# Recurrent, MLP, routed low-rank FFN and biased attention layers in sequence

A Trainium2 kernel in raw Bass, and a series of changes to it. Each change is traced through the code, then its result is given.

Every engine runs its own instruction stream with a loop `Fori(0, NB)` over two batches of 1024 tokens, and hand-written semaphores order the engines. PE fills the eight PSUM banks job by job, ACT and DVE empty them into SBUF, and `at(b, s, k)` turns a count within a batch into an absolute count by adding `b * PER_BATCH[s]` and, for four semaphores, a credit that a nop pays before the loop. In the attention part banks 0 to 3 form a ring of two slots for score maxima, bias and output transposes, banks 4 and 5 hold scores, and banks 6 and 7 gather the weighted values. The sync engine loads the weights, passes the split queries and keys through a DRAM scratch and stores `x` to `out`. GPSIMD loads `x0`, raises variances to the power -0.5 and builds `z` and the bias table `varying`.

## The inputs

The reference program's inputs, by name, type and shape:

~~~text
L0_attn_a_x: float32 [2, 1024, 128]
L0_attn_a_ln1_w: float32 [128]
L0_attn_a_ln2_w: float32 [128]
L0_attn_a_w_in: float32 [256, 128]
L0_attn_a_w_gate: float32 [256, 128]
L0_attn_a_a_param: float32 [256]
L0_attn_a_w_a: float32 [256, 256]
L0_attn_a_w_out: float32 [128, 256]
L0_attn_a_w_mlp_gate: float32 [512, 128]
L0_attn_a_w_mlp_up: float32 [512, 128]
L0_attn_a_w_mlp_down: float32 [128, 512]
L0_attn_b_Wq: float32 [128, 128]
L0_attn_b_Wk: float32 [128, 128]
L0_attn_b_Wv: float32 [128, 128]
L0_attn_b_rel_bias_table: float32 [511, 16]
L0_attn_b_ln_gamma: float32 [128]
L0_attn_b_ln_beta: float32 [128]
L0_ffn_wi: float32 [512, 128]
L0_ffn_bi: float32 [512]
L0_ffn_wo: float32 [128, 512]
L0_ffn_bo: float32 [128]
L0_ffn_lora_A: float32 [8, 16, 128]
L0_ffn_lora_B: float32 [8, 512, 16]
L0_ffn_gate_w: float32 [8, 128]
L0_ffn_gate_b: float32 [8]
~~~

## The kernel

This version passes the check below. Parts that the changes do not touch are left out, as marked.

~~~python
import numpy as np
import concourse.bass as bass
from concourse import mybir
from contextlib import ExitStack
FP32 = mybir.dt.float32
BF16 = mybir.dt.bfloat16
ALU = mybir.AluOpType
ACT = mybir.ActivationFunctionType
AXX = mybir.AxisListType.X
P = 128
NB = 2
S = 1024
NT = S // P
HALF = S // 2
TH = NT // 2
REC = 2
FC = 4
NE, RANK = 8, 16
UW = P + NE
NH, HD = 16, 8
GH = 4
NG = NH // GH
NPART = 3
STACK = NPART * NPART * HD
DEPTH = STACK + NPART
NBUF = 3
VW = 32
BIASW = 512
LAST = 510
LN_EPS, RMS_EPS = 1e-5, 1e-6
ONE_PAIR = float(np.array([0x3F803F80], np.uint32).view(np.float32)[0])
ARENA = 22 * S // 2
SCALE = float(P) ** -0.5
UNDERFLOW = -87.336544
N_CONSTS = 6 + NE
N_REC, N_MLP, N_FFN0, N_ATTN, N_OUT, N_FFN1 = range(6)
TRANSPOSED = {N_REC: 0, N_MLP: 1, N_FFN0: 2, N_ATTN: 3, N_FFN1: 4}
# ... lines 38 to 72 left out
JOBS = all_jobs()
NJOBS = len(JOBS)
INDEX = {name: i for i, (name, _, _) in enumerate(JOBS)}
BANK = {name: bank for name, bank, _ in JOBS}
N_EMPTIED = {e: sum(c == e for _, _, c in JOBS) for e in ("act", "dve")}
EMPTYING = {name: (c, sum(x[2] == c for x in JOBS[: i + 1])) for i, (name, _, c) in enumerate(JOBS)}
BEFORE = {name: ([None] + [n for n, k, _ in JOBS[:i] if k == bank])[-1] for i, (name, bank, _) in enumerate(JOBS)}
STEPS = NT * 2
MAXES = GH * NT
FAST = 13
def ring_items(g, s):
    items = []
    if s == 2 and g > 0:
        items += [("otr", g - 1), ("btr", g - 1)]
    if g + 1 < NG:
        items += [("max", g + 1, n) for n in range(MAXES * s // FAST, MAXES * (s + 1) // FAST) if n < MAXES]
    if s == FAST and g + 1 < NG:
        items.append(("mtr", g + 1))
    if s == FAST + 1:
        items.append(("bias", g))
    return items
RING = [("max", 0, n) for n in range(MAXES)] + [("mtr", 0)]
# ... lines 95 to 98 left out
SLOT = {item: i for i, item in enumerate(RING)}
NRING = len(RING)
def build(nc, x_in, out, w, tab):
    ctx = ExitStack()
    with ctx:
        def sb(name, shape, dt=FP32):
            return ctx.enter_context(nc.sbuf_tensor(name, shape, dt))
        def sem(name):
            return ctx.enter_context(nc.semaphore(name))
# ... lines 108 to 150 left out
        def carve(*shapes):
            at_, tiles_ = 0, []
            for shape in shapes:
                size = 1
                for n in shape:
                    size *= n
                assert at_ + size <= ARENA
                flat = arena[:, at_:at_ + size]
                axes = " ".join(f"a{i}" for i in range(len(shape)))
                tiles_.append(flat.rearrange(f"p ({axes}) -> p {axes}", **{f"a{i}": n for i, n in enumerate(shape)}) if len(shape) > 1 else flat)
                at_ += size
            return tiles_
# ... lines 163 to 189 left out
        cs = sb("cs", [P, P])
        negmax = sb("negmax", [P, 2, GH * NT])
        nm_rest = sb("nm_rest", [GH * NT, P])
        nm_part = sb("nm_part", [GH * NT, 2, NPART, P], BF16)
        rl = sb("rl", [P, NT, GH])
        scratch = nc.dram_tensor("qk_scratch", (2, NPART, P, S), BF16, kind="Internal").ap()
        banks = ctx.enter_context(nc.psum_tensor("banks", [P, 8, HALF], FP32))
        def ring(item):
            return banks[:, 2 * (SLOT[item] % 2):2 * (SLOT[item] % 2) + 2, :]
        def score_bank(n):
            return banks[:, 4 + n % 2, :]
        def pv_bank(q):
            return banks[:, 6 + q, :]
        w_rec, w_mlp, w_ffn, w_att, w_bias = (sem(n) for n in ("w_rec", "w_mlp", "w_ffn", "w_att", "w_bias"))
        k_ones = sem("k_ones")
        zeroed, consts, bo2_ready = sem("zeroed"), sem("consts"), sem("bo2_ready")
        x_loaded, x0_used, stored = sem("x_loaded"), sem("x0_used"), sem("stored")
        z_ready, varying_ready = sem("z_ready"), sem("varying_ready")
        filled, act_emptied, dve_emptied = sem("filled"), sem("act_emptied"), sem("dve_emptied")
        stats_ready, rstd_ready, norm_ready = sem("stats_ready"), sem("rstd_ready"), sem("norm_ready")
        one_minus_sq, root_ready, y_ready = sem("one_minus_sq"), sem("root_ready"), sem("y_ready")
# ... lines 211 to 216 left out
        negmax_split = sem("negmax_split")
        negmax_loaded = [sem(f"negmax_loaded{i}") for i in range(NG)]
        scores_filled, exp_done, pv_done, pv_out = sem("scores_filled"), sem("exp_done"), sem("pv_done"), sem("pv_out")
        bias_out = sem("bias_out")
        n_exp = NG * STEPS * GH
        PER_BATCH = {
            filled: NJOBS, act_emptied: N_EMPTIED["act"], dve_emptied: N_EMPTIED["dve"],
            stats_ready: 12, rstd_ready: 12, norm_ready: 10, one_minus_sq: REC, root_ready: REC, y_ready: REC,
            gate_sig: 2 * FC, logits_ready: 2, exps_ready: 2, second_ready: 2, exp2_ready: 2,
            u_masked: 8, h_ready: 4 * FC, qk_high: 4, qk_mid: 4, qk_low: 4,
            ring_filled: NRING, ring_emptied: NRING, negmax_split: NG,
            scores_filled: n_exp, exp_done: n_exp, pv_done: NG * STEPS, pv_out: 2 * NG, bias_out: NG,
            x0_used: 1, stored: 32, z_ready: 1, varying_ready: NG,
        }
        CREDIT = {act_emptied: 1, dve_emptied: 1, x0_used: 1, stored: 16}
        def at(b, s, k):
            return b * PER_BATCH[s] + k + CREDIT.get(s, 0)
        def emptied(b, name):
            engine, k = EMPTYING[name]
            s = act_emptied if engine == "act" else dve_emptied
            return s, at(b, s, k)
        block = ctx.enter_context(nc.Block())
        @block.sync
        def _(sp):
            for dst, src in ((ln1_w[:], w["ln1_w"]), (w_inT[:], w["w_inT"]), (w_gateT[:], w["w_gateT"]),
                             (w_aT[:], w["w_aT"].rearrange("(k p) n -> p k n", p=P)), (a_param[:], w["a_param"]),
                             (w_outT[:], w["w_outT"].rearrange("(k p) n -> p k n", p=P))):
                sp.dma_start(dst, src).then_inc(w_rec, 16)
            for dst, src in ((ln2_w[:], w["ln2_w"]), (mgT[:], w["mgT"]), (muT[:], w["muT"]),
                             (mdT[:], w["mdT"].rearrange("(k p) n -> p k n", p=P))):
                sp.dma_start(dst, src).then_inc(w_mlp, 16)
            for dst, src in ((wiT[:], w["wiT"]), (bi[:], w["bi"]), (woT[:], w["woT"].rearrange("(k p) n -> p k n", p=P)),
                             (bo[:], w["bo"]), (agT[:], w["agT"]), (bT[:], w["bT"]),
                             (gate_b[:], w["gate_b"].broadcast_to([P, NE]))):
                sp.dma_start(dst, src).then_inc(w_ffn, 16)
            for dst, src in ((wqkvT[:], w["wqkvT"].rearrange("(k p) n -> p k n", p=P)),
                             (gamma[:], w["gamma"].broadcast_to([P, P])), (beta[:], w["beta"].broadcast_to([P, P]))):
                sp.dma_start(dst, src).then_inc(w_att, 16)
            sp.dma_start(master[:], bass.AP(tensor=tab.tensor, offset=0, ap=[[1, P], [tab.shape[1], NH], [1, BIASW]])).then_inc(w_bias, 16)
            sp.dma_start(t_last[:], w["t_last"].broadcast_to([P, NH])).then_inc(w_bias, 16)
            def load_products(b, g):
                heads = slice(g * GH * HD, (g + 1) * GH * HD)
                for i in range(NPART):
                    for j in range(NPART):
                        rows = slice((i * NPART + j) * HD, (i * NPART + j + 1) * HD)
                        sp.dma_start(qs[rows, g % NBUF, :, :], scratch[0, i, heads, :].rearrange("(h d) t -> d h t", d=HD)).then_inc(qk_loaded[g % NBUF], 16)
                        sp.dma_start(ks[rows, g % NBUF, :, :], scratch[1, j, heads, :].rearrange("(h d) t -> d h t", d=HD)).then_inc(qk_loaded[g % NBUF], 16)
            def load_negmax(b, g):
                sp.wait_ge(negmax_split, at(b, negmax_split, g + 1))
                for i in range(NPART):
                    sp.dma_start(qs[STACK + i:STACK + i + 1, g % NBUF, :, :].rearrange("o h (t q) -> o (h t) q", q=P),
                                 nm_part[:, g % 2, i, :]).then_inc(negmax_loaded[g], 16)
            sp.wait_ge(k_ones, 1)
            sp.nop().then_inc(stored, CREDIT[stored])
            with sp.Fori(0, NB) as b:
                for k in range(4):
                    which, h = k // 2, k % 2
                    sp.wait_ge(qk_low, at(b, qk_low, k + 1))
                    sp.dma_start(scratch[which, :, :, h * HALF:(h + 1) * HALF].rearrange("n p t -> p n t"),
                                 qk_part[:, which, :, h * HALF:(h + 1) * HALF]).then_inc(qk_stored, 16)
                sp.wait_ge(qk_stored, b * 64 + 64)
                for g in range(NBUF):
                    load_products(b, g)
                for g in range(NG):
                    load_negmax(b, g)
                    if g >= 1 and g - 1 + NBUF < NG:
                        sp.wait_ge(scores_filled, at(b, scores_filled, g * STEPS * GH))
                        load_products(b, g - 1 + NBUF)
                for h in range(2):
                    sp.wait_ge(*emptied(b, f"R1.{h}"))
                    sp.dma_start(out[b].rearrange("(t p) d -> p t d", p=P)[:, h * TH:(h + 1) * TH, :],
                                 x[:, h * TH:(h + 1) * TH, :]).then_inc(stored, 16)
            sp.wait_ge(stored, at(NB - 1, stored, 32))
        @block.gpsimd
        def _(pool):
            pool.memset(ident[:], 0.0).then_inc(zeroed, 1)
            pool.memset(vp[:], 0.0).then_inc(zeroed, 1)
            pool.memset(neghalf[:], -0.5).then_inc(consts, 1)
            pool.memset(ones[:], 1.0).then_inc(consts, 1)
            pool.memset(tiny[:], 1e-8).then_inc(consts, 1)
            pool.memset(one_pair[:], ONE_PAIR).then_inc(consts, 1)
            for e in range(NE):
                pool.memset(rank_of[:, e:e + 1], float(NE - e)).then_inc(consts, 1)
            pool.wait_ge(zeroed, 2)
            pool.affine_select(out=ident[:], in_=ident[:], compare_op=ALU.not_equal, fill=1.0, base=0,
                               pattern=[[-1, P]], channel_multiplier=1).then_inc(consts, 1)
            pool.memset(vp[:, :, :, HD:HD + 1], 1.0).then_inc(consts, 1)
            pool.wait_ge(consts, N_CONSTS)
            def rstds(b, n):
                for h in range(2):
                    pool.wait_ge(stats_ready, at(b, stats_ready, 2 * n + h + 1))
                    pool.tensor_tensor(rstd[:, h, :], veps[:, h, :], neghalf[:], ALU.pow).then_inc(rstd_ready, 1)
            with pool.Fori(0, NB) as b:
                pool.wait_ge(x0_used, at(b, x0_used, 0))
                pool.dma_start(x0[:], x_in[b].rearrange("(t p) d -> p t d", p=P)).then_inc(x_loaded, 16)
                rstds(b, N_REC)
                pool.wait_ge(rstd_ready, at(b, rstd_ready, 2))
                pool.tensor_tensor(mr[:].rearrange("p (h t) -> p h t", h=2), mv[:, :, 0].rearrange("p (h t) -> p h t", h=2), rstd[:, :, 0:TH], ALU.mult)
                pool.drain()
                for t in range(NT):
                    last = pool.tensor_scalar(z[:, t, :], x0[:, t, :], rstd[:, t // TH, t % TH:t % TH + 1], mr[:, t:t + 1], ALU.mult, ALU.subtract)
                last.then_inc(z_ready, 1)
                for n in (N_MLP, N_FFN0, N_ATTN):
                    rstds(b, n)
                pool.wait_ge(w_bias, 32)
                for g in range(NG):
                    if g:
                        pool.wait_ge(ring_filled, at(b, ring_filled, SLOT["bias", g - 1] + 1))
                    pool.tensor_tensor(varying[:], master[:, g * GH:(g + 1) * GH, ::-1], t_last[:, g * GH:(g + 1) * GH].unsqueeze(2).broadcast_to([P, GH, BIASW]),
                                       ALU.subtract).then_inc(varying_ready, 1)
                for n in (N_OUT, N_FFN1):
                    rstds(b, n)
        @block.scalar
        def _(act):
            def take(b, name, dst, func=ACT.Identity, signal=None, **kw):
                act.wait_ge(filled, at(b, filled, INDEX[name] + 1))
                act.activation(dst, banks[:, BANK[name], :], func, **kw).then_inc(signal or act_emptied, 1)
            def half(tile, h):
                return tile[:, h * HALF:(h + 1) * HALF]
            def ffn(b, f):
                for h in range(2):
                    take(b, f"T{f}.{h}", half(hT, h))
# ... lines 339 to 345 left out
                    for c in range(FC):
                        if h:
                            act.wait_ge(h_ready, at(b, h_ready, 2 * FC * f + c + 1))
                        take(b, f"HA{f}.{h}.{c}", h0[:, c, :], ACT.Relu, bias=bi[:, c:c + 1])
                for h in range(2):
                    take(b, f"O{f}.{h}", half(oT, h), bias=bo2[:])
            act.wait_ge(consts, N_CONSTS)
            act.activation(ks[64:96].rearrange("p n h t -> p (n h t)").bitcast(FP32), one_pair[64:96].broadcast_to([32, NBUF * GH * S // 2]), ACT.Copy).then_inc(k_ones, 1)
            act.wait_ge(w_rec, 16 * 6)
            act.wait_ge(w_mlp, 16 * 4)
            act.wait_ge(w_ffn, 16 * 7)
            act.wait_ge(bo2_ready, 1)
            act.nop().then_inc(act_emptied, CREDIT[act_emptied])
            with act.Fori(0, NB) as b:
                for h in range(2):
                    take(b, f"Trec.{h}", half(hT, h), scale=ln1_w[:])
                for h in range(2):
                    for c in range(REC):
                        take(b, f"XI.{h}.{c}", half(xinT[:, c, :], h))
                for h in range(2):
                    for c in range(REC):
                        take(b, f"G.{h}.{c}", half(gT[:, c, :], h), ACT.Sigmoid)
                for c in range(REC):
                    for h in range(2):
                        take(b, f"A.{h}.{c}", half(aT[:, c, :], h), ACT.Sigmoid, bias=a_param[:, c:c + 1])
# ... lines 371 to 387 left out
                def mid(k):
                    act.wait_ge(*emptied(b, f"QK.{k // 2}.{k % 2}"))
                    act.activation(half(qk_part[:, k // 2, 1, :], k % 2), half(qk_rest[:, k // 2, :], k % 2), ACT.Copy).then_inc(qk_mid, 1)
# ... lines 391 to 395 left out
                def take_pv(g, q):
                    act.wait_ge(pv_done, at(b, pv_done, g * STEPS + STEPS - 1 + q))
                    if q == 0 and g:
                        act.wait_ge(ring_filled, at(b, ring_filled, SLOT["otr", g - 1] + 1))
                    act.activation(half(pvT, q), pv_bank(q), ACT.Copy).then_inc(pv_out, 1)
                for g in range(NG):
                    for s in range(STEPS):
# ... lines 403 to 416 left out
        def _(dve):
            def bank(name, width=HALF):
                return banks[:, BANK[name], 0:width]
            def wait_filled(b, name):
                dve.wait_ge(filled, at(b, filled, INDEX[name] + 1))
            def tiles(h):
                return slice(h * TH, (h + 1) * TH)
            def stats_half(b, n, src, h):
                for t in range(h * TH, (h + 1) * TH):
                    dve.bn_stats(stats[:, t, :], src[:, t, :])
                dve.drain()
                for t in range(h * TH, (h + 1) * TH):
                    dve.bn_aggr(mv[:, t, :], stats[:, t, :])
                dve.drain()
                mean, var = mv[:, tiles(h), 0], mv[:, tiles(h), 1]
                if n == N_MLP:
                    dve.tensor_tensor(msq[:, tiles(h)], mean, mean, ALU.mult)
                    dve.drain()
                    dve.scalar_tensor_tensor(out=veps[:, h, 0:TH], in0=var, scalar=RMS_EPS, in1=msq[:, tiles(h)],
                                             op0=ALU.add, op1=ALU.add).then_inc(stats_ready, 1)
                elif n == N_REC:
                    dve.tensor_scalar(veps[:, h, 0:TH], var, LN_EPS, None, ALU.add)
                    dve.tensor_scalar(veps[:, h, TH:2 * TH], var, 1.0 + RMS_EPS, RMS_EPS * LN_EPS, ALU.mult, ALU.add).then_inc(stats_ready, 1)
                    dve.drain()
                else:
                    dve.tensor_scalar(veps[:, h, 0:TH], var, LN_EPS, None, ALU.add).then_inc(stats_ready, 1)
            def normed_half(b, n, src, h):
                dve.wait_ge(rstd_ready, at(b, rstd_ready, 2 * n + h + 1))
                for t in range(h * TH, (h + 1) * TH):
                    r = rstd[:, h, t % TH:t % TH + 1] if n != N_REC else rstd[:, h, TH + t % TH:TH + t % TH + 1]
                    if n == N_MLP:
                        last = dve.tensor_scalar(nt[:, t, :], src[:, t, :], r, None, ALU.mult)
                    else:
                        last = dve.tensor_scalar(nt[:, t, :], src[:, t, :], mv[:, t, 0:1], r, ALU.subtract, ALU.mult)
                if n in TRANSPOSED:
                    last.then_inc(norm_ready, 1)
            def norm(b, n, src):
                for h in range(2):
                    stats_half(b, n, src, h)
                for h in range(2):
                    normed_half(b, n, src, h)
            def per_tile(v):
                return v[:].unsqueeze(2).broadcast_to([P, NT, NE])
            ranks = rank_of[:].unsqueeze(1).broadcast_to([P, NT, NE])
            def first_of(scores, top, k, pick):
                dve.tensor_tensor(key[:], scores[:], top, ALU.is_equal)
                dve.drain()
                dve.tensor_tensor(key[:], key[:], ranks, ALU.mult)
                dve.drain()
                dve.tensor_reduce(k[:], key[:], axis=AXX, op=ALU.max)
                dve.drain()
                dve.tensor_tensor(pick[:], ranks, per_tile(k), ALU.is_equal)
                dve.drain()
            def ffn(b, f):
# ... lines 471 to 481 left out
                dve.drain()
                dve.tensor_scalar(ls[:], ls[:], UNDERFLOW, None, ALU.max).then_inc(logits_ready, 1)
                dve.drain()
                first_of(ls, per_tile(zero_t), k1, pick0)
                dve.scalar_tensor_tensor(out=ls2[:].rearrange("p t e -> p (t e)"), in0=pick0[:].rearrange("p t e -> p (t e)"), scalar=-1e30,
                                         in1=ls[:].rearrange("p t e -> p (t e)"), op0=ALU.mult, op1=ALU.add)
                dve.drain()
                dve.tensor_reduce(m2[:], ls2[:], axis=AXX, op=ALU.max).then_inc(second_ready, 1)
                dve.drain()
                first_of(ls2, per_tile(m2), k2, pick1)
                dve.tensor_tensor(pickd[:], pick1[:], pick0[:], ALU.subtract)
                dve.drain()
                for j in range(NT // 2):
                    u = bank(f"U{f}.{j}", 2 * UW).rearrange("p (t c) -> p t c", c=UW)[:, :, 0:P].rearrange("p t (e r) -> p t e r", r=RANK)
                    for k, pick in enumerate((pick0, pickd)):
                        last = dve.tensor_tensor(um[:, k, 2 * j:2 * j + 2, :].rearrange("p t (e r) -> p t e r", r=RANK), u,
                                                 pick[:, 2 * j:2 * j + 2, :].unsqueeze(3).broadcast_to([P, 2, NE, RANK]), ALU.mult)
                    last.then_inc(dve_emptied, 1)
                dve.wait_ge(exps_ready, at(b, exps_ready, f + 1))
                dve.tensor_reduce(esum[:], ex[:], axis=AXX, op=ALU.add)
# ... lines 502 to 504 left out
                dve.wait_ge(exp2_ready, at(b, exp2_ready, f + 1))
                dve.scalar_tensor_tensor(out=val[:], in0=e2[:], scalar=1.0, in1=ersum[:], op0=ALU.add, op1=ALU.mult)
                for h in range(2):
                    for c in range(FC):
                        wait_filled(b, f"HB{f}.{h}.{c}")
                        dve.tensor_scalar(h1[:, c % 2, :], bank(f"HB{f}.{h}.{c}"), bi[:, c:c + 1], 0.0, ALU.add, ALU.max).then_inc(dve_emptied, 1)
                        dve.wait_ge(*emptied(b, f"HB{f}.{h}.{c}"))
                        dve.tensor_tensor(hs[:, c, h * HALF:(h + 1) * HALF], h1[:, c % 2, :], h0[:, c, :], ALU.add).then_inc(h_ready, 1)
                for h in range(2):
                    wait_filled(b, f"R{f}.{h}")
                    for t in range(h * TH, (h + 1) * TH):
                        last = dve.scalar_tensor_tensor(out=x[:, t, :], in0=bank(f"R{f}.{h}")[:, (t % TH) * P:(t % TH + 1) * P], scalar=val[:, t:t + 1],
                                                        in1=x[:, t, :], op0=ALU.mult, op1=ALU.add)
                    last.then_inc(dve_emptied, 1)
            dve.memset(zero_t[:], 0.0)
            dve.wait_ge(w_ffn, 16 * 7)
            dve.wait_ge(w_att, 16 * 3)
            dve.wait_ge(w_bias, 32)
            dve.wait_ge(consts, N_CONSTS)
            dve.tensor_scalar(bo2[:], bo[:], 2.0, None, ALU.mult).then_inc(bo2_ready, 1)
            dve.nop().then_inc(dve_emptied, CREDIT[dve_emptied])
            dve.nop().then_inc(x0_used, CREDIT[x0_used])
            with dve.Fori(0, NB) as b:
                dve.wait_ge(x_loaded, b * 16 + 16)
                norm(b, N_REC, x0)
                for c in range(REC):
                    dve.wait_ge(*emptied(b, f"A.1.{c}"))
                    dve.tensor_tensor(sT[:, c, :], aT[:, c, :], aT[:, c, :], ALU.mult)
                    dve.drain()
                    dve.tensor_scalar(sT[:, c, :], sT[:, c, :], -1.0, 1.0, ALU.mult, ALU.add).then_inc(one_minus_sq, 1)
                for c in range(REC):
                    dve.wait_ge(root_ready, at(b, root_ready, c + 1))
                    dve.tensor_tensor(sT[:, c, :], sT[:, c, :], xinT[:, c, :], ALU.mult)
                    dve.drain()
                    dve.tensor_tensor_scan(yT[:, c, :], aT[:, c, :], sT[:, c, :], 0.0, ALU.mult, ALU.add)
                    dve.drain()
                    dve.tensor_tensor(yT[:, c, :], yT[:, c, :], gT[:, c, :], ALU.mult).then_inc(y_ready, 1)
                dve.wait_ge(z_ready, at(b, z_ready, 1))
                for h in range(2):
                    wait_filled(b, f"Rrec.{h}")
                    dve.tensor_tensor(x1[:, tiles(h), :], z[:, tiles(h), :], bank(f"Rrec.{h}").rearrange("p (t d) -> p t d", d=P), ALU.add).then_inc(dve_emptied, 1)
                    dve.drain()
                    stats_half(b, N_MLP, x1, h)
                for h in range(2):
                    normed_half(b, N_MLP, x1, h)
                dve.wait_ge(stored, at(b, stored, 0))
                dve.tensor_tensor(x[:], x0[:], x1[:], ALU.add).then_inc(x0_used, 1)
                for h in range(2):
                    for c in range(FC):
                        k = h * FC + c
                        dve.wait_ge(gate_sig, at(b, gate_sig, k + 1))
                        dve.tensor_tensor(sgu[:, k % 2, :], sg[:, k % 2, :], bank(f"MG.{h}.{c}"), ALU.mult).then_inc(dve_emptied, 1)
                        wait_filled(b, f"MU.{h}.{c}")
                        dve.wait_ge(*emptied(b, f"MG.{h}.{c}"))
                        dve.tensor_tensor(m_T[:, c, h * HALF:(h + 1) * HALF], sgu[:, k % 2, :], bank(f"MU.{h}.{c}"), ALU.mult).then_inc(dve_emptied, 1)
                for h in range(2):
                    wait_filled(b, f"Rmlp.{h}")
                    dve.tensor_tensor(x[:, tiles(h), :], x[:, tiles(h), :], bank(f"Rmlp.{h}").rearrange("p (t d) -> p t d", d=P), ALU.add).then_inc(dve_emptied, 1)
                ffn(b, 0)
                dve.drain()
                norm(b, N_ATTN, x)
                def part_of(k, i):
                    return qk_part[:, k // 2, i, (k % 2) * HALF:(k % 2 + 1) * HALF]
                def rest_of(k):
                    return qk_rest[:, k // 2, (k % 2) * HALF:(k % 2 + 1) * HALF]
                def low(k):
                    dve.wait_ge(qk_mid, at(b, qk_mid, k + 1))
                    dve.tensor_tensor(part_of(k, 2), rest_of(k), part_of(k, 1), ALU.subtract).then_inc(qk_low, 1)
                for k in range(4):
                    dve.wait_ge(qk_high, at(b, qk_high, k + 1))
                    dve.tensor_tensor(rest_of(k), bank(f"QK.{k // 2}.{k % 2}"), part_of(k, 0), ALU.subtract).then_inc(dve_emptied, 1)
                    if k:
                        low(k - 1)
                low(3)
                for h in range(2):
                    wait_filled(b, f"V.{h}")
                    dve.tensor_copy(vp[:, tiles(h), :, 0:HD], bank(f"V.{h}").rearrange("p (t h d) -> p t h d", h=NH, d=HD)).then_inc(dve_emptied, 1)
                wait_filled(b, "CS")
                dve.tensor_tensor(cs[:].rearrange("p (h d) -> p h d", d=HD), bank("CS", P).rearrange("p (h d) -> p h d", d=HD),
                                  t_last[:].unsqueeze(2).broadcast_to([P, NH, HD]), ALU.mult).then_inc(dve_emptied, 1)
                for n, item in enumerate(RING):
                    kind, g = item[0], item[1]
# ... lines 587 to 592 left out
                    elif kind == "mtr":
                        rows = slot[0:GH * NT, 0, 0:P]
                        dve.tensor_copy(nm_part[:, g % 2, 0, :], rows)
                        dve.drain()
                        dve.tensor_tensor(nm_rest[:], rows, nm_part[:, g % 2, 0, :], ALU.subtract).then_inc(ring_emptied, 1)
                        dve.drain()
                        dve.tensor_copy(nm_part[:, g % 2, 1, :], nm_rest[:])
                        dve.drain()
                        dve.tensor_tensor(nm_part[:, g % 2, 2, :], nm_rest[:], nm_part[:, g % 2, 1, :], ALU.subtract).then_inc(negmax_split, 1)
                    elif kind == "bias":
                        dve.tensor_copy(biasT[:], slot[:, 0, :]).then_inc(ring_emptied, 1)
                    elif kind == "otr":
# ... lines 605 to 607 left out
                        dve.tensor_tensor(o_tok[:, :, heads].rearrange("p t (g d) -> p t g d", d=HD), o[:, :, :, 0:HD],
                                          rl[:].unsqueeze(3).broadcast_to([P, NT, GH, HD]), ALU.mult).then_inc(ring_emptied, 1)
                        dve.drain()
                    elif kind == "btr":
# ... lines 612 to 625 left out
        def _(pe):
            def begin(b, name):
                if BEFORE[name]:
                    pe.wait_ge(*emptied(b, BEFORE[name]))
                else:
                    pe.wait_ge(act_emptied, at(b, act_emptied, 0))
                    pe.wait_ge(dve_emptied, at(b, dve_emptied, 0))
            def dense(b, name, terms, start=True, stop=True):
                begin(b, name)
                for i, (lhsT, rhs) in enumerate(terms):
                    last = pe.matmul(banks[:, BANK[name], :], lhsT, rhs, start=start and i == 0, stop=stop and i == len(terms) - 1)
                last.then_inc(filled, 1)
            def flip(b, name, blocks):
                begin(b, name)
                for i, src in enumerate(blocks):
                    last = pe.transpose(banks[:, BANK[name], i * P:(i + 1) * P], src, ident[:])
                last.then_inc(filled, 1)
            def half(tile, h):
                return tile[:, h * HALF:(h + 1) * HALF]
            def chunk(tile, c):
                return tile[:, c * P:(c + 1) * P]
            def norm_T(b, n, prefix):
                for h in range(2):
                    pe.wait_ge(norm_ready, at(b, norm_ready, 2 * TRANSPOSED[n] + h + 1))
                    flip(b, f"{prefix}.{h}", [nt[:, h * TH + i, :] for i in range(TH)])
            def back(b, src_job, job):
                for h in range(2):
                    pe.wait_ge(*emptied(b, f"{src_job}.{h}"))
                    flip(b, f"{job}.{h}", [chunk(oT, h * TH + i) for i in range(TH)])
            def ffn(b, f):
                norm_T(b, (N_FFN0, N_FFN1)[f], f"T{f}")
                for j in range(NT // 2):
# ... lines 658 to 660 left out
                    for i in range(2):
                        last = pe.matmul(banks[:, BANK[name], i * UW:(i + 1) * UW], chunk(hT, 2 * j + i), agT[:], start=True, stop=True)
                    last.then_inc(filled, 1)
                def base(h, c):
                    begin(b, f"HA{f}.{h}.{c}")
                    pe.matmul(banks[:, BANK[f"HA{f}.{h}.{c}"], :], chunk(wiT, c), half(hT, h), start=True, stop=False, skip_group_check=True)
                def lora(name, h, c, k):
                    pe.matmul(banks[:, BANK[name], :], chunk(bT, c), half(umT[:, k, :], h), start=False, stop=k == 1, skip_group_check=True).then_inc(filled, 1)
# ... lines 669 to 693 left out
            with pe.Fori(0, NB) as b:
# ... lines 695 to 725 left out
                for h in range(2):
                    name = f"V.{h}"
                    begin(b, name)
                    for i in range(TH):
                        last = pe.matmul(banks[:, BANK[name], i * P:(i + 1) * P], chunk(hT, h * TH + i), wqkvT[:, 2, :], start=True, stop=True)
                    last.then_inc(filled, 1)
                begin(b, "CS")
                pe.wait_ge(*emptied(b, "V.1"))
                for t in range(NT):
                    last = pe.matmul(banks[:, BANK["CS"], 0:P], ones[:], vp[:, t, :, 0:HD], start=t == 0, stop=t == NT - 1)
                last.then_inc(filled, 1)
                pe.wait_ge(*emptied(b, "CS"))
                def ring_item(item):
# ... lines 739 to 742 left out
                    if kind == "max":
                        h, t = item[2] // NT, item[2] % NT
                        if item[2] == 0:
                            groups = len(range(g % NBUF, NG, NBUF))
                            pe.wait_ge(qk_loaded[g % NBUF], (b * groups + g // NBUF + 1) * 16 * 2 * NPART * NPART)
                        for k in range(2):
                            last = pe.matmul(slot[:, k, :], qs[0:STACK, g % NBUF, h, t * P:(t + 1) * P], ks[0:STACK, g % NBUF, h, k * HALF:(k + 1) * HALF],
                                             start=True, stop=True)
                    elif kind == "mtr":
                        pe.wait_ge(ring_emptied, at(b, ring_emptied, SLOT["max", g, MAXES - 1] + 1))
                        last = pe.transpose(slot[0:GH * NT, 0, 0:P], negmax[:, g % 2, :], ident[:])
                    elif kind == "bias":
                        pe.wait_ge(varying_ready, at(b, varying_ready, g + 1))
                        for t in range(NT - 1, TH - 1, -1):
                            skip = (NT - 1 - t) * P
                            for h in range(GH):
                                last = pe.matmul(slot[32 * h:32 * h + VW, 0, 0:BIASW - skip], vp[:, t, g * GH + h, :], varying[:, h, skip:BIASW],
                                                 start=t == NT - 1, stop=t == TH)
                    elif kind == "otr":
                        pe.wait_ge(pv_out, at(b, pv_out, 2 * g + 2))
                        for t in range(NT):
                            last = pe.transpose(slot[:, t // TH, (t % TH) * P:(t % TH + 1) * P], chunk(pvT, t), ident[:])
                    elif kind == "btr":
                        pe.wait_ge(ring_emptied, at(b, ring_emptied, SLOT["bias", g] + 1))
                        for t in range(TH):
                            last = pe.transpose(slot[:, 0, t * P:(t + 1) * P], chunk(biasT, t), ident[:])
                    last.then_inc(ring_filled, 1)
                def scores(g, s, h):
                    n = (g * STEPS + s) * GH + h
                    if n >= 2:
                        pe.wait_ge(exp_done, at(b, exp_done, n - 1))
                    if s == 0 and h == 0:
                        pe.wait_ge(negmax_loaded[g], b * 16 * NPART + 16 * NPART)
                    t, q = s // 2, s % 2
                    pe.matmul(score_bank(n), ks[0:DEPTH, g % NBUF, h, t * P:(t + 1) * P], qs[0:DEPTH, g % NBUF, h, q * HALF:(q + 1) * HALF],
                              start=True, stop=True).then_inc(scores_filled, 1)
                def weigh(step):
                    g, s = step // STEPS, step % STEPS
                    t, q = s // 2, s % 2
                    pe.wait_ge(exp_done, at(b, exp_done, (step + 1) * GH))
                    if t == 0 and g:
                        pe.wait_ge(pv_out, at(b, pv_out, 2 * (g - 1) + q + 1))
                    for h in range(GH):
                        last = pe.matmul(pv_bank(q)[32 * h:32 * h + VW, :], vp[:, t, g * GH + h, :], probs[:, step % 2, h, :],
                                         start=t == 0, stop=t == NT - 1)
                    last.then_inc(pv_done, 1)
                for n in range(MAXES):
                    ring_item(("max", 0, n))
                ring_item(("mtr", 0))
                for g in range(NG):
                    for s in range(STEPS):
                        step = g * STEPS + s
                        items = ring_items(g, s)
                        scores(g, s, 0)
# ... lines 797 to 805 left out
                        for item in items[2:]:
                            ring_item(item)
                weigh(NG * STEPS - 1)
                ring_item(("otr", NG - 1))
                ring_item(("btr", NG - 1))
                ffn(b, 1)
    return nc
def kernel(**inputs):
    import concourse.bacc as bacc
    from concourse.bass_utils import run_bass_kernel_spmd
    a = {k[3:]: np.asarray(v) for k, v in inputs.items()}
    def col(v, n=1):
        return v.reshape(n, P).T
    clipped = np.minimum(np.arange(P - 1 + BIASW), LAST)
    laid = {
        "x": a["attn_a_x"], "ln1_w": col(a["attn_a_ln1_w"]), "ln2_w": col(a["attn_a_ln2_w"]),
# ... lines 822 to 834 left out
    for name, v in laid.items():
        arrays[f"in_{name}"] = np.ascontiguousarray(v)
        aps[name] = nc.dram_tensor(f"in_{name}", v.shape, FP32, kind="ExternalInput").ap()
    out = nc.dram_tensor("out", (NB, S, P), FP32, kind="ExternalOutput").ap()
# ... lines 839 to 841 left out
~~~

## The check

Each version is built for the chip and then run in the instruction-level simulator with its race detector on. The run must end, and the outputs must be finite and agree with the reference within bounds. A version can fail by a data race (a PSUM bank conflict among them), a semaphore race, a deadlock, NaN or inf, wrong values, a read of memory that it has not written, or a refusal by the build. The simulator fills memory that was never written with NaN and refuses most reads of bytes that still belong to an earlier tile.

## Change 1, to the kernel above

~~~diff
--- before.py
+++ after.py
@@ -547,7 +547,7 @@
                     stats_half(b, N_MLP, x1, h)
                 for h in range(2):
                     normed_half(b, N_MLP, x1, h)
-                dve.wait_ge(stored, at(b, stored, 0))
+                dve.wait_ge(stored, b * 32)
                 dve.tensor_tensor(x[:], x0[:], x1[:], ALU.add).then_inc(x0_used, 1)
                 for h in range(2):
                     for c in range(FC):
~~~

Before the vector engine writes `x` from `x0` and `x1`, it now waits for `stored` to reach `b * 32` instead of `at(b, stored, 0)`. Two things are to be checked: whether the wait passes in the first batch before any store is issued, and whether in the second batch that count is reached only once both stores of the previous batch have finished reading `x`.

In the first batch `b * 32` is 0, so the wait passes at once. The stores of that batch wait for `emptied(b, f"R1.{h}")`, which DVE raises later in the same batch, so no store can be reading `x` yet. The first place holds.

In the second batch the count is 32. SP's nop has already paid `CREDIT[stored]`, which is 16, and each of the first batch's two stores adds 16: one of them brings `stored` to 32, the other to 48. The count therefore stands for the credit and a single store.

The two stores read `x[:, h * TH:(h + 1) * TH, :]`, four tiles each, and SP issues the second without waiting for the first to land. By the Trainium skill's DMA page they need not complete in issue order, so either can meet the wait. DVE then runs `dve.tensor_tensor(x[:], x0[:], x1[:], ALU.add)` over all eight tiles while the other store may still be reading its four, and second-batch values can reach `out[0]`.

Verdict: it fails with a semaphore race.

Result: the version failed with a semaphore race.

~~~text
SemaphoreRace: DVE (I-2091) waits for semaphore $111 stored >= 32, which can be met by SP (I-206) (incremented it to 32) and also by SP (I-214) (incremented it to 48): on hardware the wait may pass after either.
~~~

## Change 2, to the kernel above

~~~diff
--- before.py
+++ after.py
@@ -226,11 +226,10 @@
             u_masked: 8, h_ready: 4 * FC, qk_high: 4, qk_mid: 4, qk_low: 4,
             ring_filled: NRING, ring_emptied: NRING, negmax_split: NG,
             scores_filled: n_exp, exp_done: n_exp, pv_done: NG * STEPS, pv_out: 2 * NG, bias_out: NG,
-            x0_used: 1, stored: 32, z_ready: 1, varying_ready: NG,
+            x0_used: 1, z_ready: 1, varying_ready: NG,
         }
-        CREDIT = {act_emptied: 1, dve_emptied: 1, x0_used: 1, stored: 16}
         def at(b, s, k):
-            return b * PER_BATCH[s] + k + CREDIT.get(s, 0)
+            return b * PER_BATCH[s] + k
         def emptied(b, name):
             engine, k = EMPTYING[name]
             s = act_emptied if engine == "act" else dve_emptied
@@ -267,7 +266,6 @@
                     sp.dma_start(qs[STACK + i:STACK + i + 1, g % NBUF, :, :].rearrange("o h (t q) -> o (h t) q", q=P),
                                  nm_part[:, g % 2, i, :]).then_inc(negmax_loaded[g], 16)
             sp.wait_ge(k_ones, 1)
-            sp.nop().then_inc(stored, CREDIT[stored])
             with sp.Fori(0, NB) as b:
                 for k in range(4):
                     which, h = k // 2, k % 2
@@ -286,7 +284,7 @@
                     sp.wait_ge(*emptied(b, f"R1.{h}"))
                     sp.dma_start(out[b].rearrange("(t p) d -> p t d", p=P)[:, h * TH:(h + 1) * TH, :],
                                  x[:, h * TH:(h + 1) * TH, :]).then_inc(stored, 16)
-            sp.wait_ge(stored, at(NB - 1, stored, 32))
+            sp.wait_ge(stored, NB * 32)
         @block.gpsimd
         def _(pool):
             pool.memset(ident[:], 0.0).then_inc(zeroed, 1)
@@ -355,7 +353,6 @@
             act.wait_ge(w_mlp, 16 * 4)
             act.wait_ge(w_ffn, 16 * 7)
             act.wait_ge(bo2_ready, 1)
-            act.nop().then_inc(act_emptied, CREDIT[act_emptied])
             with act.Fori(0, NB) as b:
                 for h in range(2):
                     take(b, f"Trec.{h}", half(hT, h), scale=ln1_w[:])
@@ -522,8 +519,6 @@
             dve.wait_ge(w_bias, 32)
             dve.wait_ge(consts, N_CONSTS)
             dve.tensor_scalar(bo2[:], bo[:], 2.0, None, ALU.mult).then_inc(bo2_ready, 1)
-            dve.nop().then_inc(dve_emptied, CREDIT[dve_emptied])
-            dve.nop().then_inc(x0_used, CREDIT[x0_used])
             with dve.Fori(0, NB) as b:
                 dve.wait_ge(x_loaded, b * 16 + 16)
                 norm(b, N_REC, x0)
@@ -547,7 +542,7 @@
                     stats_half(b, N_MLP, x1, h)
                 for h in range(2):
                     normed_half(b, N_MLP, x1, h)
-                dve.wait_ge(stored, at(b, stored, 0))
+                dve.wait_ge(stored, b * 32)
                 dve.tensor_tensor(x[:], x0[:], x1[:], ALU.add).then_inc(x0_used, 1)
                 for h in range(2):
                     for c in range(FC):
~~~

The change removes `CREDIT`, the nops that paid it into `stored`, `act_emptied`, `dve_emptied` and `x0_used`, and its term in `at`, and writes the `stored` waits as plain counts. Two things are to be checked: whether every wait on those four semaphores still names the count its producers reach, and whether PE reads weights and constants only after they are ready without the credited first wait in `begin`.

`at` now returns `b * PER_BATCH[s] + k`. Each counter lost its nop, and each wait lost the equal term: 1 for `act_emptied`, `dve_emptied` and `x0_used`, 16 for `stored`. `x0_used` rises once per batch, and Pool waits for 0, then 1. `stored` gains 32 per batch; DVE waits for 0, then 32, which needs both earlier stores, and the final 64 needs all four.

In the first batch `begin` waits for 0 at a bank's first job. DVE passes `w_ffn` 112, `w_att` 48, `w_bias` 32 and `consts` 14 before its loop, so the `norm_ready` that `norm_T` awaits ahead of its `flip` with `ident` follows all of them.

ACT passes `w_rec` 96 and `w_mlp` 64 before its loop, hence before `take(b, f"Trec.{h}", half(hT, h), scale=ln1_w[:])`, the first write of `hT`. The credit was paid ahead of that write and could not order reads of `hT`; PE work that follows the write follows the weight loads too.

Verdict: it passes the check.

Result: the version passed the check.

## Change 3, on top of change 2

~~~diff
--- before.py
+++ after.py
@@ -775,8 +775,8 @@
                     g, s = step // STEPS, step % STEPS
                     t, q = s // 2, s % 2
                     pe.wait_ge(exp_done, at(b, exp_done, (step + 1) * GH))
-                    if t == 0 and g:
-                        pe.wait_ge(pv_out, at(b, pv_out, 2 * (g - 1) + q + 1))
+                    if t == 0:
+                        pe.wait_ge(pv_out, at(b, pv_out, 2 * (g - 1) + q + 1 if g else 0))
                     for h in range(GH):
                         last = pe.matmul(pv_bank(q)[32 * h:32 * h + VW, :], vp[:, t, g * GH + h, :], probs[:, step % 2, h, :],
                                          start=t == 0, stop=t == NT - 1)
~~~

In `weigh`, the wait on `pv_out` at `t == 0` now also runs for the first head group, with the count `at(b, pv_out, 0)`. Two things are to be checked: whether that count stands for every `take_pv` of the earlier batches and none of the present one, and whether ACT can make those increments without needing the matmuls that this wait holds back.

`PER_BATCH[pv_out]` is `2 * NG`, which is 8, and `at` adds no credit in the version it starts from, so the new count is 0 in the first batch and 8 in the second. Eight is one `take_pv` for each of four groups and two `q`. The ninth increment belongs to `take_pv(0, 0)` of the second batch, which waits for `pv_done` 64 + 15 = 79, fifteen `weigh` steps into that batch. The new wait stands in the first two steps, where `s // 2` is 0, so the count it sees there includes nothing of the present batch.

The last increments of the first batch need `pv_done` 63 and 64, which `weigh(NG * STEPS - 1)` and the steps ahead of it raise. After that step PE itself runs `ring_item(("otr", NG - 1))`, whose wait is `at(b, pv_out, 2 * g + 2)`, 8 for `g` = 3. PE passes that before its loop turns, so the new wait is already met on arrival and holds back no matmul that ACT needs.

Verdict: it passes the check.

Result: the version passed the check.

## Change 4, to the kernel above

~~~diff
--- before.py
+++ after.py
@@ -311,10 +311,8 @@
                 pool.dma_start(x0[:], x_in[b].rearrange("(t p) d -> p t d", p=P)).then_inc(x_loaded, 16)
                 rstds(b, N_REC)
                 pool.wait_ge(rstd_ready, at(b, rstd_ready, 2))
-                pool.tensor_tensor(mr[:].rearrange("p (h t) -> p h t", h=2), mv[:, :, 0].rearrange("p (h t) -> p h t", h=2), rstd[:, :, 0:TH], ALU.mult)
-                pool.drain()
                 for t in range(NT):
-                    last = pool.tensor_scalar(z[:, t, :], x0[:, t, :], rstd[:, t // TH, t % TH:t % TH + 1], mr[:, t:t + 1], ALU.mult, ALU.subtract)
+                    last = pool.tensor_scalar(z[:, t, :], x0[:, t, :], mv[:, t, 0:1], rstd[:, t // TH, t % TH:t % TH + 1], ALU.subtract, ALU.mult)
                 last.then_inc(z_ready, 1)
                 for n in (N_MLP, N_FFN0, N_ATTN):
                     rstds(b, n)
@@ -322,8 +320,9 @@
                 for g in range(NG):
                     if g:
                         pool.wait_ge(ring_filled, at(b, ring_filled, SLOT["bias", g - 1] + 1))
-                    pool.tensor_tensor(varying[:], master[:, g * GH:(g + 1) * GH, ::-1], t_last[:, g * GH:(g + 1) * GH].unsqueeze(2).broadcast_to([P, GH, BIASW]),
-                                       ALU.subtract).then_inc(varying_ready, 1)
+                    for h in range(GH):
+                        last = pool.tensor_scalar(varying[:, h, :], master[:, g * GH + h, ::-1], t_last[:, g * GH + h:g * GH + h + 1], None, ALU.subtract)
+                    last.then_inc(varying_ready, 1)
                 for n in (N_OUT, N_FFN1):
                     rstds(b, n)
         @block.scalar
~~~

GPSIMD now computes `z` directly from `mv` and `rstd` without `mr` and its drain, and fills `varying` with one `tensor_scalar` per head instead of one `tensor_tensor`. Two things are to be checked: whether `mv` keeps the first norm's means until the last `z` tile has been computed, and whether `varying_ready` rises only after all `GH` heads of `varying` are written with their own `t_last` columns.

DVE writes `mv` in `stats_half(b, N_REC, x0, h)`, drains, and raises `stats_ready` on a later instruction; `rstds(b, N_REC)` waits for both halves. The next write of `mv` is in `stats_half(b, N_MLP, x1, h)`, behind `dve.wait_ge(z_ready, at(b, z_ready, 1))`. `z_ready` rises on the eighth `tensor_scalar`. By the Trainium skill's GPSIMD page each core starts an instruction after its share of the one before, and completion joins all eight cores, so the earlier seven are done too. The means stand throughout, and `(x0 - mean) * rstd` equals the old `x0 * rstd - mean * rstd`.

Head `h` writes `varying[:, h, :]` from row `g * GH + h` of `master`, reversed, and column `g * GH + h` of `t_last`, the same pair that the broadcast formed. The increment sits on the fourth call, and the same core order makes its completion cover all four. `varying_ready` still rises once per group, four per batch, which matches PE's `g + 1`; for `g` above 0 the overwrite still waits for the previous `bias` item in `ring_filled`.

Verdict: it passes the check.

Result: the version passed the check.

## Change 5, on top of change 4

~~~diff
--- before.py
+++ after.py
@@ -321,7 +321,7 @@
                     if g:
                         pool.wait_ge(ring_filled, at(b, ring_filled, SLOT["bias", g - 1] + 1))
                     for h in range(GH):
-                        last = pool.tensor_scalar(varying[:, h, :], master[:, g * GH + h, ::-1], t_last[:, g * GH + h:g * GH + h + 1], None, ALU.subtract)
+                        last = pool.tensor_scalar(varying[:, h, :], master[:, g * GH + h, :], t_last[:, g * GH + h:g * GH + h + 1], None, ALU.subtract)
                     last.then_inc(varying_ready, 1)
                 for n in (N_OUT, N_FFN1):
                     rstds(b, n)
~~~

The per-head subtraction into `varying` now reads `master` along its last axis in forward order, where it read it with a step of -1. Two things are to be checked: whether the columns of `varying` stand in the order that the `bias` matmuls assume with `varying[:, h, skip:BIASW]`, and whether `biasT` then holds each token's bias at the position where the `btr` transposes take it.

The load of `master` uses `ap=[[1, P], [tab.shape[1], NH], [1, BIASW]]`, so `master[p, h, j]` is entry `p + j` of a head's row in `tab`. The `bias` matmuls pair key token 128t + p with `varying[:, h, skip:BIASW]`, where `skip = (NT - 1 - t) * P`, so output column i uses column c = skip + i. In the version it starts from that is entry p + 511 - c = (128t + p) - i - 385, key minus column for all four values of `t`. Now it is p + c = p + i + 896 - 128t. Neighbouring keys 895 and 896 take entries i + 255 and i, which are 255 apart where they were 1 apart.

`btr` transposes `chunk(biasT, t)`, so column i is taken as token i. At `t` = 7 that column now sums the entries belonging to column 511 - i, and at `t` = 6 those of column 255 - i, which for i above 255 is no column. The sums mix entries of different tokens, so `biasT` holds wrong bias terms and they reach the output.

Verdict: it gives wrong values.

Result: the version gave wrong values.

~~~text
output 0 (2, 1024, 128): relative error 3.976e-02 (under 2e-2 is asked for); farthest at (1, 23, 114): -1.1841776371002197 for -2.414780378341675
~~~
